# A change to a kernel

A Trainium2 kernel in raw Bass. Each change is traced through the code before it is run; then its result is given, and at the end why.

## The inputs

The reference program's inputs, by name, type and shape:

~~~text
x: float32 [8192, 128]
adj: float32 [8192, 8192]
L0_gnn_N: float32 [8192, 128]
L0_gnn_W_in: float32 [128, 128]
L0_gnn_b_in: float32 [128]
L0_gnn_g1: float32 [256]
L0_gnn_be1: float32 [256]
L0_gnn_W1: float32 [512, 256]
L0_gnn_b1: float32 [512]
L0_gnn_g2: float32 [512]
L0_gnn_be2: float32 [512]
L0_gnn_W2: float32 [128, 512]
L0_gnn_b2: float32 [128]
L1_gnn_weight: float32 [128, 128]
L1_gnn_bias: float32 [128]
~~~

## The kernel

This version passes the check below. Parts that the changes do not touch are left out, as marked.

~~~python
from contextlib import ExitStack
import concourse.bass as bass
from concourse import mybir
F32 = mybir.dt.float32
F32R = mybir.dt.float32r
ALU = mybir.AluOpType
ACT = mybir.ActivationFunctionType
P = 128
D = 128
NODES = 8192
H = 512
EPS = 1e-5
SLOPE = 0.01
BANK = 512
GROUP = 2048
GROUPS = NODES // GROUP
BANKS = GROUP // BANK
TILES = NODES // P
CHUNK = BANK // P
CHUNKS = NODES // BANK
RING = 4
TURNS = TILES // RING
KT = 2 * D // P
QT = H // P
HALF = GROUP // 2
HALVES = 2
PAIRS = 4
SPLIT = (1,)
NT_PIECE = 4
SCRATCH = 1024
def gnn_kernel(nc, adjT, x_rows, n_rows, nT, w_inT, b_in, g1, be1, w1T, b1, g2, be2, w2T, b2,
               weight, bias, out_rows):
    with ExitStack() as ctx:
        top = [-(-nc.sbuf_base // 64) * 64]
        def at(name, shape, dt=F32, offset=None):
            size = 4
            for n in shape[1:]:
                size *= n
            if offset is None:
                offset = top[0]
                top[0] += -(-size // 32) * 32
            return nc.alloc_sbuf_tensor_at(name, shape, dt, offset=offset)
        ring = at("ring", [P, RING, GROUP])
# ... lines 44 to 51 left out
        nTs = hid[:, :, 1, :]
        degacc = [hid[:, 4 * b:4 * b + 4, 2, :] for b in range(2)]
# ... lines 54 to 56 left out
        def x1_chunk(c):
            return hid[:, bass.ds(c, 1), 2, :].squeeze(1)
        def x1_tile(c, i):
            return hid[:, bass.ds(c, 1), 2, i * D:(i + 1) * D].squeeze(1)
        def x_tile(c, i):
            return hid[:, bass.ds(c, 1), 3, i * D:(i + 1) * D].squeeze(1)
        def ring_half(s, h):
            return ring[:, s, h * HALF:(h + 1) * HALF].rearrange("p (a b) -> p a b", b=BANK)
# ... lines 65 to 75 left out
        n_parts = at("n_parts", [P, 2, 2, BANK], F32R, offset=work + 20 * BANK)
# ... lines 77 to 85 left out
        g1_s = at("g1_s", [P, KT])
        be1_s = at("be1_s", [P, KT])
# ... lines 88 to 114 left out
        acc = ctx.enter_context(nc.psum_tensor("acc", [P, BANKS, BANK], F32))
        ps = [ctx.enter_context(nc.psum_tensor(f"ps{i}", [P, BANK], F32)) for i in range(4)]
        def sem(name):
            return ctx.enter_context(nc.semaphore(name))
        win_in, w_in_l, xn_in, stored = (
            sem(n) for n in ("win_in", "w_in_l", "xn_in", "stored"))
        x_in = [sem(f"x_in{i}") for i in range(4)]
        nT_in = [sem(f"nT_in{i}") for i in range(CHUNKS // NT_PIECE)]
        xn_first = [sem(f"xn_first{c}") for c in range(4)]
        adj_in = [sem(f"adj_in{s}") for s in range(RING)]
        const_ok, ident_ok = sem("const_ok"), sem("ident_ok")
        ln_part, ln_var, ln_rstd, ln_shift = sem("ln_part"), sem("ln_var"), sem("ln_rstd"), sem("ln_shift")
        rows_norm, rows_turned, turned_kept, mh_made, mh_kept = (
            sem(n) for n in ("rows_norm", "rows_turned", "turned_kept", "mh_made", "mh_kept"))
        staged, tile_summed, deg_added = sem("staged"), sem("tile_summed"), sem("deg_added")
        hi_staged, lo_staged, hi_split, lo_split = (
            sem(n) for n in ("hi_staged", "lo_staged", "hi_split", "lo_split"))
        m2n_kept, deg_made, deg_kept, bn1_seen = (
            sem(n) for n in ("m2n_kept", "deg_made", "deg_kept", "bn1_seen"))
        xn_made = sem("xn_made")
        dve_step, pool_step = sem("dve_step"), sem("pool_step")
        m2n_hi_ok, m2n_lo_ok, w1_hi_ok, w1_lo_ok, n_hi_ok, n_lo_ok, n_used = (
            sem(n) for n in ("m2n_hi_ok", "m2n_lo_ok", "w1_hi_ok", "w1_lo_ok", "n_hi_ok",
                             "n_lo_ok", "n_used"))
        bn_var, bn_rstd, shift_ok, cvec_made, scaled_ok = (
            sem(n) for n in ("bn_var", "bn_rstd", "shift_ok", "cvec_made", "scaled_ok"))
        z_made, z_biased, h_kept, h_seen = sem("z_made"), sem("z_biased"), sem("h_kept"), sem("h_seen")
        y_made, y_biased, y_kept, y_turned, x1_made = sem("y_made"), sem("y_biased"), sem("y_kept"), sem("y_turned"), sem("x1_made")
        deg_final, d_ok = sem("deg_final"), sem("d_ok")
        ln2_var, ln2_rstd, ln2_shift = sem("ln2_var"), sem("ln2_rstd"), sem("ln2_shift")
        rows2_norm, rows2_turned, turned2_kept, sup_made, hi_kept, lo_kept = (
            sem(n) for n in ("rows2_norm", "rows2_turned", "turned2_kept", "sup_made", "hi_kept", "lo_kept"))
        bias_added = sem("bias_added")
        staged2, split_hi, split_lo, half_summed = (
            sem(n) for n in ("staged2", "split_hi", "split_lo", "half_summed"))
        sum_kept, sum_turned, out_made = sem("sum_kept"), sem("sum_turned"), sem("out_made")
        PASS = GROUPS * TILES
        x_pieces = ((0, 2), (2, 4), (4, 10), (10, CHUNKS))
        def cols(t, n=1):
            return bass.ds(t, n)
        block = ctx.enter_context(nc.Block())
        @block.sync
        def _(sp):
            xr_d = x_rows.rearrange("p (c j) -> p c j", j=BANK)
            def load_x(i):
                a, b = x_pieces[i]
                sp.dma_start(xr[:, a:b, :], xr_d[:, a:b, :]).then_inc(x_in[i], 16)
            def load_tile(tile, s):
                sp.dma_start(ring[:, s, :], adjT[tile]).then_inc(adj_in[s], 16)
            load_x(0)
            sp.dma_start(w_in_s[:, :], w_inT).then_inc(win_in, 16)
            sp.dma_start(b_in_s[:, :], b_in.partition_broadcast(P)).then_inc(win_in, 16)
            load_tile(0, 0)
            load_x(1)
            load_tile(1, 1)
            load_tile(2, 2)
            load_x(2)
            load_tile(3, 3)
            def next_turn(k):
                for s in range(RING):
                    sp.wait_ge(tile_summed, RING * (k - 1) + s + 1)
                    sp.wait_ge(deg_added, RING * (k - 1) + s + 1)
                    load_tile(RING * k + s, s)
            next_turn(1)
            load_x(3)
            with sp.Fori(2, TURNS // 2) as k:
                next_turn(k)
            sp.dma_start(w1_s[:, :, :], w1T.rearrange("(k p) h -> p k h", p=P)).then_inc(w_in_l, 16)
            sp.dma_start(w2_s[:, :, :], w2T.rearrange("(k p) h -> p k h", p=P)).then_inc(w_in_l, 16)
            sp.dma_start(w_s[:, :], weight).then_inc(w_in_l, 16)
            sp.dma_start(bias_s[:, :], bias.partition_broadcast(P)).then_inc(w_in_l, 16)
            for dst, src in ((g1_s, g1), (be1_s, be1), (b1_s, b1), (g2_s, g2), (be2_s, be2), (b2_s, b2)):
                sp.dma_start(dst[:, :], src).then_inc(w_in_l, 16)
            with sp.Fori(TURNS // 2, TURNS) as k:
                next_turn(k)
            for i, a in enumerate(range(0, CHUNKS, NT_PIECE)):
                next_turn(TURNS + 2 * i)
                sp.dma_start(nTs[:, a:a + NT_PIECE, :], nT.rearrange("p (c j) -> p c j", j=BANK)[
                    :, a:a + NT_PIECE, :]).then_inc(nT_in[i], 16)
                next_turn(TURNS + 2 * i + 1)
            with sp.Fori(TURNS + 2 * CHUNKS // NT_PIECE, PASS // RING) as k:
                next_turn(k)
            for s in range(RING):
                sp.wait_ge(tile_summed, PASS - RING + s + 1)
                sp.wait_ge(deg_added, PASS - RING + s + 1)
                load_tile(s, s)
            for c in range(4):
                sp.wait_ge(y_made, c + 1)
                sp.dma_start(x1_chunk(c), xr_d[:, c, :]).then_inc(xn_first[c], 16)
                sp.dma_start(hid[:, c, 3, :], n_rows.rearrange("p (c j) -> p c j", j=BANK)[:, c, :])\
                    .then_inc(xn_first[c], 16)
            with sp.Fori(1, PASS // RING) as k:
                for s in range(RING):
                    sp.wait_ge(split_lo, HALVES * (RING * (k - 1) + s + 1))
                    load_tile(RING * k + s, s)
            with sp.Fori(0, CHUNKS) as c:
                sp.wait_ge(out_made, c + 1)
                sp.dma_start(out_rows.rearrange("p (c j) -> p c j", j=BANK)[:, bass.ds(c, 1), :].squeeze(1),
                             x1_chunk(c)).then_inc(stored, 16)
            sp.wait_ge(stored, 16 * CHUNKS)
        @block.gpsimd
        def _(pool):
            pool.memset(ident[:, :], 0.0).then_inc(const_ok, 1)
            pool.memset(ones[:, :], 1.0).then_inc(const_ok, 1)
            pool.memset(mhalf[:, :], -0.5).then_inc(const_ok, 1)
            pool.wait_ge(const_ok, 3)
            pool.affine_select(out=ident[:, :], in_=ident[:, :], compare_op=ALU.not_equal, fill=1.0,
                               base=0, pattern=[[-1, P]], channel_multiplier=1).then_inc(ident_ok, 1)
            def row_scales(c, var, rstd, shift):
                at4 = cols(CHUNK * c, CHUNK)
                pool.wait_ge(var, c + 1)
                pool.tensor_tensor(ln_rs[:, at4], ln_ve[:, at4], mhalf[:, :], ALU.pow).then_inc(rstd, 1)
                pool.wait_ge(rstd, c + 1)
                pool.tensor_tensor(ln_sh[:, at4], ln_neg[:, at4], ln_rs[:, at4], ALU.mult).then_inc(shift, 1)
            with pool.Fori(0, CHUNKS) as c:
                row_scales(c, ln_var, ln_rstd, ln_shift)
            for k in range(KT):
                pool.wait_ge(bn_var, k + 1)
                pool.tensor_tensor(bn_rs[:, k:k + 1], bn_ve[:, k:k + 1], mhalf[:, 0:1], ALU.pow).then_inc(bn_rstd, 1)
            pool.wait_ge(deg_final, 1)
            with pool.Fori(0, CHUNKS) as c:
                at4 = cols(CHUNK * c, CHUNK)
                pool.tensor_tensor(dinv[:, at4], deg[:, at4], mhalf[:, :], ALU.pow).then_inc(pool_step, 1)
            pool.wait_ge(bn_var, KT + 1)
            pool.tensor_tensor(bn_rs[:, :], bn_ve[:, :], mhalf[:, 0:QT], ALU.pow).then_inc(bn_rstd, 1)
            def add_rows(c):
                if isinstance(c, int) and c < 4:
                    pool.wait_ge(xn_first[c], 32)
                else:
                    pool.wait_ge(xn_in, 32 * (c - 3))
                pool.tensor_tensor(x1_chunk(c), x1_chunk(c), hid[:, cols(c), 3, :].squeeze(1),
                                   ALU.add).then_inc(xn_made, 1)
            add_rows(0)
            add_rows(1)
# ... lines 249 to 255 left out
            row_scales(CHUNKS - 1, ln2_var, ln2_rstd, ln2_shift)
            pool.wait_ge(rows2_norm, CHUNKS * CHUNK)
            with pool.Fori(0, CHUNKS) as c:
                for i in range(CHUNK):
                    pool.tensor_tensor(x1_tile(c, i), x1_tile(c, i), bias_s[:, :], ALU.add).then_inc(bias_added, 1)
        @block.scalar
        def _(act):
            def normalise(c, rows, shift, done, turned, tiles=CHUNK):
                act.wait_ge(shift, c + 1)
                if turned is not None:
                    act.wait_ge(turned, c)
                for i in range(CHUNK):
                    t = CHUNK * c + i
                    act.activation(hn[:, i, :], rows(c, i), ACT.Relu, bias=ln_sh[:, cols(t)],
                                   scale=ln_rs[:, cols(t)]).then_inc(done, 1)
            def mh_tile(t, s):
                return hid[:, cols(t), 0, s * D:(s + 1) * D].squeeze(1)
            def feed_tile(g, k, s, first=False):
                tile = TILES * g + RING * k + s
                if not first:
                    act.wait_ge(tile_summed, tile - RING + 1)
                if s not in SPLIT:
                    act.activation(stage[:, s, :], mh_tile(k, s), ACT.Copy).then_inc(staged, 1)
                    return
                act.activation(stage_hi[:, s, :], mh_tile(k, s), ACT.Copy).then_inc(hi_staged, 1)
                act.wait_ge(adj_in[s], 16 * (TURNS * g + k + 1))
                for h in range(HALVES):
                    act.activation(first_halves[h][0], ring_half(s, h), ACT.Copy).then_inc(hi_split, 1)
            def first_turn(k, first=False, ahead=True):
                act.wait_ge(mh_kept, k + 1)
                for s in range(RING):
                    feed_tile(0, k, s, first)
                    if s == 2 and ahead:
                        normalise(k + 2, x_tile, ln_shift, rows_norm, rows_turned)
            def keep_group(g):
                act.wait_ge(tile_summed, TILES * (g + 1))
                for j in range(BANKS):
                    act.activation(m2nT[:, bass.ds(GROUP * g + BANK * j, BANK)], acc[:, j, :],
                                   ACT.Copy).then_inc(m2n_kept, 1)
            normalise(0, x_tile, ln_shift, rows_norm, None)
# ... lines 296 to 302 left out
            def split_m2n(c):
                act.wait_ge(m2n_kept, c + 1)
                act.activation(parts[:, c, 3, :], m2nT[:, c * BANK:(c + 1) * BANK], ACT.Copy)\
                    .then_inc(m2n_hi_ok, 1)
            def split_w1(k):
                act.wait_ge(shift_ok, k + 1)
                act.activation(w1_parts[k][:, 0, :], w1_s[:, k, :], ACT.Copy,
                               scale=bn_s[:, k:k + 1]).then_inc(w1_hi_ok, 1)
            def split_n(c, b):
                if not isinstance(c, int) or c >= 2:
                    act.wait_ge(n_used, c - 1)
                act.activation(n_parts[:, b, 0, :], nTs[:, cols(c), :].squeeze(1), ACT.Copy).then_inc(n_hi_ok, 1)
            for g in range(1, GROUPS):
                feed_tile(g, 0, 0)
# ... lines 317 to 334 left out
            def keep_z(c):
                for q in range(QT):
                    act.wait_ge(z_made, QT * c + q + 1)
                    act.activation(hid[:, cols(c), q, :].squeeze(1), ps[q][:, :], ACT.Identity,
                                   bias=c1[:, q:q + 1]).then_inc(z_biased, 1)
# ... lines 340 to 344 left out
            keep_z(CHUNKS - 1)
            def keep_y(c, first=False):
                act.wait_ge(y_made, c + 1)
                if not first:
                    act.wait_ge(y_turned, c)
                act.activation(yT[:, :], ps[2][:, :], ACT.Identity, bias=c2[:, 0:1]).then_inc(y_biased, 1)
                if isinstance(c, int) and c < 4:
                    return
                act.wait_ge(xn_made, c)
                act.dma_start(x1_chunk(c), x_rows.rearrange("p (c j) -> p c j", j=BANK)[
                    :, cols(c), :].squeeze(1)).then_inc(xn_in, 16)
                act.dma_start(hid[:, cols(c), 3, :].squeeze(1), n_rows.rearrange("p (c j) -> p c j", j=BANK)[
                    :, cols(c), :].squeeze(1)).then_inc(xn_in, 16)
            def keep_hi(c):
                act.wait_ge(sup_made, c + 1)
                for i in range(CHUNK):
                    act.activation(parts[:, cols(c), 0, i * D:(i + 1) * D].squeeze(1),
                                   ps[3][:, i * D:(i + 1) * D], ACT.Copy,
                                   scale=dsc[:, cols(CHUNK * c + i)]).then_inc(hi_kept, 1)
            act.wait_ge(scaled_ok, 2)
            keep_y(0, first=True)
# ... lines 366 to 372 left out
            normalise(2, x1_tile, ln2_shift, rows2_norm, rows2_turned)
            def split_tile(g, k, s, first=False):
                tile = TILES * g + RING * k + s
                if not first:
                    act.wait_ge(half_summed, HALVES * (tile - RING + 1))
                for n, to in enumerate((stage_hi, stage_lo)):
                    act.activation(to[:, s, :], parts[:, cols(k), n, s * D:(s + 1) * D].squeeze(1).bitcast(F32),
                                   ACT.Copy).then_inc(staged2, 1)
                act.wait_ge(adj_in[s], 16 * (TURNS * (GROUPS + g) + k + 1))
                for h in range(HALVES):
                    pair = HALVES * (s % 2) + h
                    if not (first and s < 2):
                        act.wait_ge(half_summed, HALVES * tile + h - PAIRS + 1)
                    act.activation(halves[:, pair, 0], ring_half(s, h), ACT.Copy).then_inc(split_hi, 1)
            def made_turn(k, first=False, y=True, norm=True, support=True):
                act.wait_ge(lo_kept, CHUNK * (k + 1))
                split_tile(0, k, 0, first)
                if support:
                    keep_hi(k + 1)
                split_tile(0, k, 1, first)
                split_tile(0, k, 2, first)
                split_tile(0, k, 3, first)
                if y:
                    keep_y(k + 4)
                if norm:
                    normalise(k + 3, x1_tile, ln2_shift, rows2_norm, rows2_turned)
# ... lines 399 to 405 left out
            def keep_sums(g):
                act.wait_ge(half_summed, HALVES * TILES * (g + 1))
                for j in range(BANKS):
                    if g:
                        act.wait_ge(sum_turned, BANKS * (g - 1) + j + 1)
                    act.activation(sumT[:, j, :], acc[:, j, :], ACT.Copy).then_inc(sum_kept, 1)
# ... lines 412 to 421 left out
        def _(dve):
            steps = [0]
            def step(ins):
                steps[0] += 1
                ins.then_inc(dve_step, 1)
                dve.wait_ge(dve_step, steps[0])
            def plain():
                dve.wait_ge(const_ok, 3)
            def carry():
                dve.tensor_copy(tick[:, :], ones[:, :])
            def row_stats(c, rows, part, var, first=False):
                plain()
                for i in range(CHUNK):
                    last = dve.bn_stats(ln_bn[:, i, :], rows(c, i))
                last.then_inc(part, 1)
                dve.wait_ge(part, 3 * c + 1)
                carry()
                for i in range(CHUNK):
                    last = dve.bn_aggr(ln_mv[:, i, :], ln_bn[:, i, :])
                last.then_inc(part, 1)
                dve.wait_ge(part, 3 * c + 2)
                at4 = cols(CHUNK * c, CHUNK)
                dve.tensor_scalar(ln_neg[:, at4], ln_mv[:, :, 0], -1.0, None, ALU.mult).then_inc(part, 1)
                dve.tensor_scalar(ln_ve[:, at4], ln_mv[:, :, 1], EPS, None, ALU.add).then_inc(var, 1)
                dve.wait_ge(part, 3 * c + 3)
                dve.wait_ge(var, c + 1)
            def keep_turned(c):
                dve.wait_ge(rows_turned, c + 1)
                if not isinstance(c, int) or c:
                    dve.wait_ge(mh_made, c)
                dve.tensor_copy(hT[:, :], ps[0][:, :]).then_inc(turned_kept, 1)
            def keep_mh(c):
                dve.wait_ge(mh_made, c + 1)
                dve.tensor_tensor(hid[:, cols(c), 0, :].squeeze(1).rearrange("p (i d) -> p i d", d=D),
                                  ps[1][:, :].rearrange("p (i d) -> p i d", d=D),
                                  b_in_s[:, :].unsqueeze(1).broadcast_to([P, CHUNK, D]),
                                  ALU.add).then_inc(mh_kept, 1)
            def add_tile(g, k, s):
                tile, sums = TILES * g + RING * k + s, degacc[g % 2]
                dve.wait_ge(adj_in[s], 16 * (TURNS * g + k + 1))
                if isinstance(k, int) and k == 0 and s == 0:
                    if g >= 2:
                        dve.wait_ge(deg_made, g - 1)
                    dve.tensor_copy(sums, ring[:, s, :].rearrange("p (a b) -> p a b", b=BANK)).then_inc(deg_added, 1)
                else:
                    if s in SPLIT:
                        dve.wait_ge(hi_staged, TURNS * g + k + 1)
                        dve.tensor_tensor(stage_lo1[:, s, :], hid[:, cols(k), 0, s * D:(s + 1) * D].squeeze(1),
                                          stage_hi[:, s, :].bitcast(F32), ALU.subtract).then_inc(lo_staged, 1)
                        for h in range(HALVES):
                            dve.wait_ge(hi_split, HALVES * (TURNS * g + k) + h + 1)
                            dve.tensor_tensor(first_halves[h][1], ring_half(s, h),
                                              first_halves[h][0].bitcast(F32), ALU.subtract).then_inc(lo_split, 1)
                    dve.wait_ge(deg_added, tile)
                    dve.tensor_tensor(sums, sums, ring[:, s, :].rearrange("p (a b) -> p a b", b=BANK),
                                      ALU.add).then_inc(deg_added, 1)
            dve.wait_ge(x_in[0], 16)
            row_stats(0, x_tile, ln_part, ln_var)
            row_stats(1, x_tile, ln_part, ln_var)
            dve.wait_ge(win_in, 32)
            keep_turned(0)
            keep_mh(0)
            dve.wait_ge(x_in[1], 16)
            row_stats(2, x_tile, ln_part, ln_var)
            def first_turn(k, make=True, stats=True):
                if make:
                    keep_turned(k + 1)
                for s in range(RING):
                    add_tile(0, k, s)
                    if s == 1 and make:
                        keep_mh(k + 1)
                if stats:
                    row_stats(k + 3, x_tile, ln_part, ln_var)
            def keep_degrees(g):
                dve.wait_ge(deg_made, g + 1)
                dve.tensor_copy(deg[:, bass.ds(GROUP // P * g, GROUP // P)],
                                ps[2][:, 0:GROUP // P]).then_inc(deg_kept, 1)
            def m2n_stats(c):
                dve.wait_ge(m2n_kept, c + 1)
                dve.bn_stats(bn1_st[:, 1, c, :], m2nT[:, c * BANK:(c + 1) * BANK]).then_inc(bn1_seen, 1)
            def nT_stats(c):
                dve.bn_stats(bn1_st[:, 0, c, :], nTs[:, c, :]).then_inc(bn1_seen, 1)
            first_turn(0)
            dve.wait_ge(x_in[2], 16)
            with dve.Fori(1, x_pieces[3][0] - 3) as k:
                first_turn(k)
            dve.wait_ge(x_in[3], 16)
            with dve.Fori(x_pieces[3][0] - 3, CHUNKS - 3) as k:
                first_turn(k)
            first_turn(CHUNKS - 3, stats=False)
            first_turn(CHUNKS - 2, stats=False)
            first_turn(CHUNKS - 1, make=False, stats=False)
            def rest_of_m2n(c):
                dve.wait_ge(m2n_hi_ok, c + 1)
                dve.wait_ge(bn1_seen, (0 if c < BANKS else CHUNKS) + c + 1)
                dve.tensor_tensor(m2n_lo[:, c * BANK:(c + 1) * BANK], m2nT[:, c * BANK:(c + 1) * BANK],
                                  parts[:, c, 3, :].bitcast(F32), ALU.subtract).then_inc(m2n_lo_ok, 1)
            def rest_of_n(c, b):
                dve.wait_ge(n_hi_ok, c + 1)
                dve.tensor_tensor(n_parts[:, b, 1, :], nTs[:, cols(c), :].squeeze(1),
                                  n_parts[:, b, 0, :].bitcast(F32), ALU.subtract).then_inc(n_lo_ok, 1)
            def bn_moments(st, k, count):
                step(dve.bn_aggr(bn_mv[:, k, :], st[:, k, :, :].rearrange("p c s -> p (c s)")))
                dve.tensor_scalar(bn_ve[:, k:k + 1], bn_mv[:, k, 1:2], EPS, None, ALU.add).then_inc(count, 1)
            def bn_shift(k, gamma, beta, rstd):
                dve.wait_ge(bn_rstd, rstd)
                step(dve.tensor_tensor(bn_s[:, k], bn_rs[:, k], gamma[:, k], ALU.mult))
                step(dve.tensor_tensor(bn_ms[:, k], bn_mv[:, k, 0], bn_s[:, k], ALU.mult))
                dve.tensor_tensor(bn_t[:, k], beta[:, k], bn_ms[:, k], ALU.subtract).then_inc(shift_ok, 1)
            def rest_of_w1(k):
                dve.wait_ge(w1_hi_ok, k + 1)
                dve.scalar_tensor_tensor(out=w1_parts[k][:, 1, :], in0=w1_s[:, k, :], scalar=bn_s[:, k:k + 1],
                                         in1=w1_parts[k][:, 0, :].bitcast(F32), op0=ALU.mult,
                                         op1=ALU.subtract).then_inc(w1_lo_ok, 1)
            for g in range(1, GROUPS):
                for s in range(RING):
# ... lines 538 to 543 left out
                for k in range(2, 3 + CHUNKS // 2):
                    for s in range(RING):
                        add_tile(g, k, s)
                        if k == 2:
                            rest_of_m2n(BANKS * (g - 1) + s)
                        elif g == 1 and s % 2:
                            c = 2 * (k - 3) + s // 2
                            if c % NT_PIECE == 0:
                                dve.wait_ge(nT_in[c // NT_PIECE], 16)
                            nT_stats(c)
                if g == 2:
                    dve.wait_ge(w_in_l, 16 * 10)
                    dve.wait_ge(bn1_seen, CHUNKS + BANKS * 2)
                    bn_moments(bn1_st, 0, bn_var)
                    bn_shift(slice(0, 1), g1_s, be1_s, 1)
                with dve.Fori(3 + CHUNKS // 2, TURNS) as k:
                    for s in range(RING):
                        add_tile(g, k, s)
                if g == 2:
                    rest_of_w1(0)
            for c in range(2):
                rest_of_n(c, c)
            keep_degrees(GROUPS - 1)
            for j in range(BANKS):
                m2n_stats(BANKS * (GROUPS - 1) + j)
            dve.wait_ge(bn1_seen, 2 * CHUNKS)
            bn_moments(bn1_st, 1, bn_var)
            bn_shift(slice(1, 2), g1_s, be1_s, 2)
            rest_of_w1(1)
            dve.wait_ge(cvec_made, 1)
            dve.tensor_tensor(c1[:, :], acc[:, 0, 0:QT], b1_s[:, :], ALU.add).then_inc(scaled_ok, 1)
            for j in range(BANKS):
                rest_of_m2n(BANKS * (GROUPS - 1) + j)
            dve.wait_ge(deg_kept, GROUPS)
            step(dve.tensor_scalar(dzero[:, :], deg[:, :], 0.0, None, ALU.is_equal))
            dve.tensor_tensor(deg[:, :], deg[:, :], dzero[:, :], ALU.add).then_inc(deg_final, 1)
            def leaky(u):
                return dve.scalar_tensor_tensor(out=u, in0=u, scalar=SLOPE, in1=u, op0=ALU.mult, op1=ALU.max)
            def keep_h(c):
                for q in range(QT + 1):
                    if q < QT:
                        dve.wait_ge(z_biased, QT * c + q + 1)
                        leaky(hid[:, cols(c), q, :].squeeze(1)).then_inc(h_kept, 1)
                    if q:
                        plain()
                        dve.wait_ge(h_kept, QT * c + q)
                        dve.bn_stats(bn2_st[:, q - 1, cols(c), :].squeeze(1),
                                     hid[:, cols(c), q - 1, :].squeeze(1)).then_inc(h_seen, 1)
            with dve.Fori(0, CHUNKS - 3, 2) as c:
                for b in range(2):
                    keep_h(c + b)
                    rest_of_n(c + b + 2, b)
            keep_h(CHUNKS - 2)
            keep_h(CHUNKS - 1)
            dve.wait_ge(h_seen, CHUNKS * QT)
            for k in range(QT):
                last = dve.bn_aggr(bn_mv[:, k, :], bn2_st[:, k, :, :].rearrange("p c s -> p (c s)"))
            step(last)
            dve.tensor_scalar(bn_ve[:, :], bn_mv[:, :, 1], EPS, None, ALU.add).then_inc(bn_var, 1)
            bn_shift(slice(0, QT), g2_s, be2_s, KT + 1)
            dve.wait_ge(cvec_made, 2)
            step(dve.tensor_tensor(c2[:, :], acc[:, 0, 0:1], b2_s[:, :], ALU.add))
            for q in range(QT):
                last = dve.tensor_scalar(w2_s[:, q, :], w2_s[:, q, :], bn_s[:, q:q + 1], None, ALU.mult)
            last.then_inc(scaled_ok, 1)
            def leave_y(c):
                dve.wait_ge(y_biased, c + 1)
                leaky(yT[:, :]).then_inc(y_kept, 1)
            def make_x1(c):
                dve.wait_ge(xn_made, c + 1)
                dve.wait_ge(y_turned, c + 1)
                dve.tensor_tensor(x1_chunk(c), x1_chunk(c), ps[0][:, :], ALU.add).then_inc(x1_made, 1)
                plain()
                dve.wait_ge(x1_made, c + 1)
# ... lines 618 to 627 left out
                dve.tensor_scalar(ln_neg[:, at4], ln_mv[:, :, 0], -1.0, None, ALU.mult).then_inc(ln_part, 1)
                dve.tensor_scalar(ln_ve[:, at4], ln_mv[:, :, 1], EPS, None, ALU.add).then_inc(ln2_var, 1)
                dve.wait_ge(ln_part, 3 * (CHUNKS + c) + 3)
                dve.wait_ge(ln2_var, c + 1)
            def keep_turned2(c):
                dve.wait_ge(rows2_turned, c + 1)
                if not isinstance(c, int) or c:
                    dve.wait_ge(sup_made, c)
                dve.tensor_copy(hT[:, :], ps[1][:, :]).then_inc(turned2_kept, 1)
            def keep_lo(c):
                dve.wait_ge(hi_kept, CHUNK * (c + 1))
                for i in range(CHUNK):
                    dve.scalar_tensor_tensor(
                        out=parts[:, cols(c), 1, i * D:(i + 1) * D].squeeze(1),
                        in0=ps[3][:, i * D:(i + 1) * D], scalar=dsc[:, cols(CHUNK * c + i)],
                        in1=parts[:, cols(c), 0, i * D:(i + 1) * D].squeeze(1).bitcast(F32),
                        op0=ALU.mult, op1=ALU.subtract).then_inc(lo_kept, 1)
            leave_y(0)
            dve.wait_ge(pool_step, CHUNKS)
            step(dve.tensor_tensor(dzero[:, :], dinv[:, :], dzero[:, :], ALU.mult))
            dve.tensor_tensor(dsc[:, :], dinv[:, :], dzero[:, :], ALU.subtract).then_inc(d_ok, 1)
            dve.wait_ge(d_ok, 1)
            make_x1(0)
# ... lines 651 to 658 left out
            def rest_of_tile(g, k, s):
                tile = TILES * g + RING * k + s
                for h in range(HALVES):
                    pair = HALVES * (s % 2) + h
                    dve.wait_ge(split_hi, HALVES * tile + h + 1)
                    dve.tensor_tensor(halves[:, pair, 1], ring_half(s, h),
                                      halves[:, pair, 0].bitcast(F32), ALU.subtract).then_inc(split_lo, 1)
            def made_turn(k, y=True, x1=True, turned=True, support=True):
                rest_of_tile(0, k, 0)
# ... lines 668 to 678 left out
            def finish_chunk(c, j):
                dve.wait_ge(sum_turned, c + 1)
                for i in range(CHUNK):
                    last = dve.scalar_tensor_tensor(
                        out=x1_tile(c, i), in0=ps[j][:, i * D:(i + 1) * D], scalar=dsc[:, cols(CHUNK * c + i)],
                        in1=x1_tile(c, i), op0=ALU.mult, op1=ALU.add)
                last.then_inc(out_made, 1)
# ... lines 686 to 691 left out
            for g in range(1, GROUPS):
                rest_of_tile(g, 0, 0)
                rest_of_tile(g, 0, 1)
                if g == 1:
                    dve.wait_ge(bias_added, TILES)
                for s in range(RING):
                    rest_of_tile(g, (s + 2) // RING, (s + 2) % RING)
# ... lines 699 to 707 left out
        def _(pe):
            def turn_rows(c, kept, norm, to, done):
                pe.wait_ge(norm, CHUNK * (c + 1))
                if not isinstance(c, int) or c:
                    pe.wait_ge(kept, c)
                for i in range(CHUNK):
                    last = pe.transpose(to[:, i * D:(i + 1) * D], hn[:, i, :], ident[:, :])
                last.then_inc(done, 1)
            def make_mh(c):
                pe.wait_ge(turned_kept, c + 1)
                if not isinstance(c, int) or c:
                    pe.wait_ge(mh_kept, c)
                for i in range(CHUNK):
                    last = pe.matmul(ps[1][:, i * D:(i + 1) * D], hT[:, i * D:(i + 1) * D], w_in_s[:, :],
                                     start=True, stop=True)
                last.then_inc(mh_made, 1)
            def sum_tile(g, k, s, start=False, stop=False):
                tile, turn = TILES * g + RING * k + s, TURNS * g + k
                pe.wait_ge(adj_in[s], 16 * (turn + 1))
                if s in SPLIT:
                    pe.wait_ge(hi_staged, turn + 1)
                    pe.wait_ge(lo_staged, turn + 1)
                    for h, (hi, lo) in enumerate(first_halves):
                        pe.wait_ge(hi_split, HALVES * turn + h + 1)
                        for n, (w, a) in enumerate(((stage_hi, hi), (stage_lo1, hi), (stage_hi, lo))):
                            if n == 2:
                                pe.wait_ge(lo_split, HALVES * turn + h + 1)
                            for j in range(2):
                                last = pe.matmul(acc[:, 2 * h + j, :], w[:, s, :], a[:, j, :],
                                                 start=False, stop=False)
                    last.then_inc(tile_summed, 1)
                    return
                pe.wait_ge(staged, (RING - len(SPLIT)) * turn + s + 1 - sum(x < s for x in SPLIT))
                for j in range(BANKS):
                    if start and g:
                        pe.wait_ge(m2n_kept, BANKS * (g - 1) + j + 1)
                    last = pe.matmul(acc[:, j, :], stage[:, s, :], ring[:, s, j * BANK:(j + 1) * BANK],
                                     start=start, stop=stop)
                last.then_inc(tile_summed, 1)
            pe.wait_ge(ident_ok, 1)
            turn_rows(0, turned_kept, rows_norm, ps[0], rows_turned)
            pe.wait_ge(win_in, 32)
            make_mh(0)
            def first_turn(k, make=True, first=False, end=False):
                if make:
                    turn_rows(k + 1, turned_kept, rows_norm, ps[0], rows_turned)
                for s in range(RING):
                    sum_tile(0, k, s, start=first and s == 0, stop=end and s == RING - 1)
                    if s == 1 and make:
                        make_mh(k + 1)
            def make_degrees(g):
                pe.wait_ge(deg_added, TILES * (g + 1))
                if g:
                    pe.wait_ge(deg_kept, g)
                for i in range(GROUP // P):
                    last = pe.matmul(ps[2][:, i:i + 1],
                                     degacc[g % 2][:, i // CHUNK, i % CHUNK * P:(i % CHUNK + 1) * P],
                                     ones[:, :], start=True, stop=True)
                last.then_inc(deg_made, 1)
            first_turn(0, first=True)
            with pe.Fori(1, TURNS - 1) as k:
                first_turn(k)
            first_turn(TURNS - 1, make=False, end=True)
# ... lines 771 to 781 left out
            def add_z(c, q, k, hi, lo):
                w_hi, w_lo = (w1_parts[k][:, n, q * P:(q + 1) * P] for n in range(2))
                pe.matmul(ps[q][:, :], w_hi, hi, start=k == 0, stop=False)
                pe.matmul(ps[q][:, :], w_lo, hi, start=False, stop=False)
                return pe.matmul(ps[q][:, :], w_hi, lo, start=False, stop=k == KT - 1)
            def z_of_n(c, b, first=False):
                pe.wait_ge(n_lo_ok, c + 1)
                for q in range(QT):
                    if not first:
                        pe.wait_ge(z_biased, QT * (c - 1) + q + 1)
                    last = add_z(c, q, 0, n_parts[:, b, 0, :], n_parts[:, b, 1, :])
                last.then_inc(n_used, 1)
            def z_of_m2n(c):
                pe.wait_ge(m2n_lo_ok, c + 1)
                for q in range(QT):
                    add_z(c, q, 1, parts[:, cols(c), 3, :].squeeze(1),
                          m2n_lo[:, bass.ds(BANK * c, BANK)]).then_inc(z_made, 1)
            pe.wait_ge(w1_lo_ok, 1)
            pe.wait_ge(deg_kept, GROUPS)
            z_of_n(0, 0, first=True)
            pe.wait_ge(m2n_kept, CHUNKS)
# ... lines 803 to 820 left out
            pe.wait_ge(scaled_ok, 2)
            def make_y(c, first=False):
                if not first:
                    pe.wait_ge(y_biased, c)
                for q in range(QT):
                    last = pe.matmul(ps[2][:, :], w2_s[:, q, :], hid[:, cols(c), q, :].squeeze(1),
                                     start=q == 0, stop=q == QT - 1)
                last.then_inc(y_made, 1)
            def turn_y(c):
                pe.wait_ge(y_kept, c + 1)
                if not isinstance(c, int) or c:
                    pe.wait_ge(x1_made, c)
                for i in range(CHUNK):
                    last = pe.transpose(ps[0][:, i * D:(i + 1) * D], yT[:, i * P:(i + 1) * P], ident[:, :])
                last.then_inc(y_turned, 1)
            def make_support(c):
                pe.wait_ge(turned2_kept, c + 1)
                if not isinstance(c, int) or c:
                    pe.wait_ge(lo_kept, CHUNK * c)
                for i in range(CHUNK):
                    last = pe.matmul(ps[3][:, i * D:(i + 1) * D], hT[:, i * D:(i + 1) * D], w_s[:, :],
                                     start=True, stop=True)
                last.then_inc(sup_made, 1)
            def turn_rows2(c):
                turn_rows(c, turned2_kept, rows2_norm, ps[1], rows2_turned)
# ... lines 846 to 858 left out
            def sum_tile2(g, k, s, start=False, stop=False):
                tile = TILES * g + RING * k + s
                pe.wait_ge(staged2, 2 * tile + 2)
                for h in range(HALVES):
                    hi, lo = (halves[:, HALVES * (s % 2) + h, n] for n in range(2))
                    pe.wait_ge(split_hi, HALVES * tile + h + 1)
                    for n, (w, a) in enumerate(((stage_hi, hi), (stage_lo, hi), (stage_hi, lo))):
                        if n == 2:
                            pe.wait_ge(split_lo, HALVES * tile + h + 1)
                        for j in range(2):
                            if start and n == 0 and g:
# ... lines 870 to 873 left out
            def turn_sums(c, j):
                pe.wait_ge(sum_kept, c + 1)
                if c >= BANKS:
                    pe.wait_ge(out_made, c - BANKS + 1)
                for i in range(CHUNK):
                    last = pe.transpose(ps[j][:, i * D:(i + 1) * D], sumT[:, j, i * P:(i + 1) * P], ident[:, :])
                last.then_inc(sum_turned, 1)
# ... lines 881 to 911 left out
def kernel(x, adj, L0_gnn_N, L0_gnn_W_in, L0_gnn_b_in, L0_gnn_g1, L0_gnn_be1, L0_gnn_W1, L0_gnn_b1,
# ... lines 913 to 916 left out
    def rows(a):
        return np.ascontiguousarray(np.asarray(a).reshape(TILES, P, D).transpose(1, 0, 2).reshape(P, NODES))
    def columns(a):
        return np.ascontiguousarray(np.asarray(a).reshape(-1, P).T)
# ... lines 921 to 933 left out
    args = [nc.dram_tensor(name, a.shape, F32, kind="ExternalInput").ap() for name, a in arrays.items()]
    out_rows = nc.dram_tensor("out_rows", (P, NODES), F32, kind="ExternalOutput").ap()
# ... lines 936 to 940 left out
~~~

## The check

Each version is built for the chip and then run in the instruction-level simulator with its race detector on. The run must end, and the outputs must be finite and agree with the reference within bounds. A version can fail by a data race, a semaphore race, a deadlock, NaN or inf, wrong values, a read of memory that it has not written, or a refusal by the build. The simulator fills memory that was never written with NaN and refuses most reads of bytes that still belong to an earlier tile.

## Change 1, to the kernel above

~~~diff
--- before.py
+++ after.py
@@ -25,7 +25,8 @@
 HALF = GROUP // 2
 HALVES = 2
 PAIRS = 4
-SPLIT = (1,)
+SPLIT = (1, 3)
+SUMS = 3
 NT_PIECE = 4
 SCRATCH = 1024
 def gnn_kernel(nc, adjT, x_rows, n_rows, nT, w_inT, b_in, g1, be1, w1T, b1, g2, be2, w2T, b2,
@@ -129,6 +130,7 @@
         staged, tile_summed, deg_added = sem("staged"), sem("tile_summed"), sem("deg_added")
         hi_staged, lo_staged, hi_split, lo_split = (
             sem(n) for n in ("hi_staged", "lo_staged", "hi_split", "lo_split"))
+        parts_used, deg_added_p = sem("parts_used"), sem("deg_added_p")
         m2n_kept, deg_made, deg_kept, bn1_seen = (
             sem(n) for n in ("m2n_kept", "deg_made", "deg_kept", "bn1_seen"))
         xn_made = sem("xn_made")
@@ -150,6 +152,10 @@
         sum_kept, sum_turned, out_made = sem("sum_kept"), sem("sum_turned"), sem("out_made")
         PASS = GROUPS * TILES
         x_pieces = ((0, 2), (2, 4), (4, 10), (10, CHUNKS))
+        def split_tiles(turn, s):
+            return len(SPLIT) * turn + sum(x < s for x in SPLIT)
+        def ring_banks(s):
+            return ring[:, s, :].rearrange("p (a b) -> p a b", b=BANK)
         def cols(t, n=1):
             return bass.ds(t, n)
         block = ctx.enter_context(nc.Block())
@@ -174,6 +180,7 @@
                 for s in range(RING):
                     sp.wait_ge(tile_summed, RING * (k - 1) + s + 1)
                     sp.wait_ge(deg_added, RING * (k - 1) + s + 1)
+                    sp.wait_ge(deg_added_p, RING * (k - 1) + s + 1)
                     load_tile(RING * k + s, s)
             next_turn(1)
             load_x(3)
@@ -197,6 +204,7 @@
             for s in range(RING):
                 sp.wait_ge(tile_summed, PASS - RING + s + 1)
                 sp.wait_ge(deg_added, PASS - RING + s + 1)
+                sp.wait_ge(deg_added_p, PASS - RING + s + 1)
                 load_tile(s, s)
             for c in range(4):
                 sp.wait_ge(y_made, c + 1)
@@ -226,15 +234,56 @@
                 pool.tensor_tensor(ln_rs[:, at4], ln_ve[:, at4], mhalf[:, :], ALU.pow).then_inc(rstd, 1)
                 pool.wait_ge(rstd, c + 1)
                 pool.tensor_tensor(ln_sh[:, at4], ln_neg[:, at4], ln_rs[:, at4], ALU.mult).then_inc(shift, 1)
-            with pool.Fori(0, CHUNKS) as c:
-                row_scales(c, ln_var, ln_rstd, ln_shift)
-            for k in range(KT):
+            def add_tile(g, k, s):
+                turn, sums = TURNS * g + k, degacc[g % 2][:, SUMS:, :]
+                pool.wait_ge(adj_in[s], 16 * (turn + 1))
+                if isinstance(k, int) and k == 0 and s == 0:
+                    if g >= 2:
+                        pool.wait_ge(deg_made, g - 1)
+                    pool.tensor_copy(sums, ring_banks(s)[:, SUMS:, :]).then_inc(deg_added_p, 1)
+                else:
+                    pool.wait_ge(deg_added_p, RING * turn + s)
+                    pool.tensor_tensor(sums, sums, ring_banks(s)[:, SUMS:, :], ALU.add).then_inc(deg_added_p, 1)
+            def add_turn(g, k):
+                for s in range(RING):
+                    add_tile(g, k, s)
+            def bn1_rstd(k):
                 pool.wait_ge(bn_var, k + 1)
                 pool.tensor_tensor(bn_rs[:, k:k + 1], bn_ve[:, k:k + 1], mhalf[:, 0:1], ALU.pow).then_inc(bn_rstd, 1)
-            pool.wait_ge(deg_final, 1)
-            with pool.Fori(0, CHUNKS) as c:
+            def rest_of_n(c, b):
+                pool.wait_ge(n_hi_ok, c + 1)
+                pool.tensor_tensor(n_parts[:, b, 1, :], nTs[:, cols(c), :].squeeze(1),
+                                   n_parts[:, b, 0, :].bitcast(F32), ALU.subtract).then_inc(n_lo_ok, 1)
+            def degree_powers(c):
                 at4 = cols(CHUNK * c, CHUNK)
                 pool.tensor_tensor(dinv[:, at4], deg[:, at4], mhalf[:, :], ALU.pow).then_inc(pool_step, 1)
+            row_scales(0, ln_var, ln_rstd, ln_shift)
+            row_scales(1, ln_var, ln_rstd, ln_shift)
+            row_scales(2, ln_var, ln_rstd, ln_shift)
+            add_turn(0, 0)
+            with pool.Fori(1, TURNS - 2) as k:
+                row_scales(k + 2, ln_var, ln_rstd, ln_shift)
+                add_turn(0, k)
+            add_turn(0, TURNS - 2)
+            add_turn(0, TURNS - 1)
+            for g in range(1, GROUPS):
+                add_turn(g, 0)
+                with pool.Fori(1, 3 + CHUNKS // 2) as k:
+                    add_turn(g, k)
+                if g == 2:
+                    bn1_rstd(0)
+                with pool.Fori(3 + CHUNKS // 2, TURNS) as k:
+                    add_turn(g, k)
+            for c in range(2):
+                rest_of_n(c, c)
+            bn1_rstd(1)
+            pool.wait_ge(deg_final, 1)
+            with pool.Fori(0, CHUNKS - 3, 2) as c:
+                for b in range(2):
+                    rest_of_n(c + b + 2, b)
+                    degree_powers(c + b)
+            degree_powers(CHUNKS - 2)
+            degree_powers(CHUNKS - 1)
             pool.wait_ge(bn_var, KT + 1)
             pool.tensor_tensor(bn_rs[:, :], bn_ve[:, :], mhalf[:, 0:QT], ALU.pow).then_inc(bn_rstd, 1)
             def add_rows(c):
@@ -280,6 +329,8 @@
                 act.activation(stage_hi[:, s, :], mh_tile(k, s), ACT.Copy).then_inc(hi_staged, 1)
                 act.wait_ge(adj_in[s], 16 * (TURNS * g + k + 1))
                 for h in range(HALVES):
+                    if not (first and s == SPLIT[0]):
+                        act.wait_ge(parts_used, HALVES * (split_tiles(TURNS * g + k, s) - 1) + h + 1)
                     act.activation(first_halves[h][0], ring_half(s, h), ACT.Copy).then_inc(hi_split, 1)
             def first_turn(k, first=False, ahead=True):
                 act.wait_ge(mh_kept, k + 1)
@@ -457,24 +508,24 @@
                                   b_in_s[:, :].unsqueeze(1).broadcast_to([P, CHUNK, D]),
                                   ALU.add).then_inc(mh_kept, 1)
             def add_tile(g, k, s):
-                tile, sums = TILES * g + RING * k + s, degacc[g % 2]
+                tile, sums = TILES * g + RING * k + s, degacc[g % 2][:, :SUMS, :]
                 dve.wait_ge(adj_in[s], 16 * (TURNS * g + k + 1))
                 if isinstance(k, int) and k == 0 and s == 0:
                     if g >= 2:
                         dve.wait_ge(deg_made, g - 1)
-                    dve.tensor_copy(sums, ring[:, s, :].rearrange("p (a b) -> p a b", b=BANK)).then_inc(deg_added, 1)
+                    dve.tensor_copy(sums, ring_banks(s)[:, :SUMS, :]).then_inc(deg_added, 1)
                 else:
                     if s in SPLIT:
-                        dve.wait_ge(hi_staged, TURNS * g + k + 1)
+                        n_split = split_tiles(TURNS * g + k, s)
+                        dve.wait_ge(hi_staged, n_split + 1)
                         dve.tensor_tensor(stage_lo1[:, s, :], hid[:, cols(k), 0, s * D:(s + 1) * D].squeeze(1),
                                           stage_hi[:, s, :].bitcast(F32), ALU.subtract).then_inc(lo_staged, 1)
                         for h in range(HALVES):
-                            dve.wait_ge(hi_split, HALVES * (TURNS * g + k) + h + 1)
+                            dve.wait_ge(hi_split, HALVES * n_split + h + 1)
                             dve.tensor_tensor(first_halves[h][1], ring_half(s, h),
                                               first_halves[h][0].bitcast(F32), ALU.subtract).then_inc(lo_split, 1)
                     dve.wait_ge(deg_added, tile)
-                    dve.tensor_tensor(sums, sums, ring[:, s, :].rearrange("p (a b) -> p a b", b=BANK),
-                                      ALU.add).then_inc(deg_added, 1)
+                    dve.tensor_tensor(sums, sums, ring_banks(s)[:, :SUMS, :], ALU.add).then_inc(deg_added, 1)
             dve.wait_ge(x_in[0], 16)
             row_stats(0, x_tile, ln_part, ln_var)
             row_stats(1, x_tile, ln_part, ln_var)
@@ -516,10 +567,6 @@
                 dve.wait_ge(bn1_seen, (0 if c < BANKS else CHUNKS) + c + 1)
                 dve.tensor_tensor(m2n_lo[:, c * BANK:(c + 1) * BANK], m2nT[:, c * BANK:(c + 1) * BANK],
                                   parts[:, c, 3, :].bitcast(F32), ALU.subtract).then_inc(m2n_lo_ok, 1)
-            def rest_of_n(c, b):
-                dve.wait_ge(n_hi_ok, c + 1)
-                dve.tensor_tensor(n_parts[:, b, 1, :], nTs[:, cols(c), :].squeeze(1),
-                                  n_parts[:, b, 0, :].bitcast(F32), ALU.subtract).then_inc(n_lo_ok, 1)
             def bn_moments(st, k, count):
                 step(dve.bn_aggr(bn_mv[:, k, :], st[:, k, :, :].rearrange("p c s -> p (c s)")))
                 dve.tensor_scalar(bn_ve[:, k:k + 1], bn_mv[:, k, 1:2], EPS, None, ALU.add).then_inc(count, 1)
@@ -555,14 +602,15 @@
                     dve.wait_ge(w_in_l, 16 * 10)
                     dve.wait_ge(bn1_seen, CHUNKS + BANKS * 2)
                     bn_moments(bn1_st, 0, bn_var)
-                    bn_shift(slice(0, 1), g1_s, be1_s, 1)
-                with dve.Fori(3 + CHUNKS // 2, TURNS) as k:
+                with dve.Fori(3 + CHUNKS // 2, TURNS - 1) as k:
                     for s in range(RING):
                         add_tile(g, k, s)
                 if g == 2:
+                    bn_shift(slice(0, 1), g1_s, be1_s, 1)
+                for s in range(RING):
+                    add_tile(g, TURNS - 1, s)
+                if g == 2:
                     rest_of_w1(0)
-            for c in range(2):
-                rest_of_n(c, c)
             keep_degrees(GROUPS - 1)
             for j in range(BANKS):
                 m2n_stats(BANKS * (GROUPS - 1) + j)
@@ -592,7 +640,6 @@
             with dve.Fori(0, CHUNKS - 3, 2) as c:
                 for b in range(2):
                     keep_h(c + b)
-                    rest_of_n(c + b + 2, b)
             keep_h(CHUNKS - 2)
             keep_h(CHUNKS - 1)
             dve.wait_ge(h_seen, CHUNKS * QT)
@@ -725,17 +772,19 @@
                 tile, turn = TILES * g + RING * k + s, TURNS * g + k
                 pe.wait_ge(adj_in[s], 16 * (turn + 1))
                 if s in SPLIT:
-                    pe.wait_ge(hi_staged, turn + 1)
-                    pe.wait_ge(lo_staged, turn + 1)
+                    n_split = split_tiles(turn, s)
+                    pe.wait_ge(hi_staged, n_split + 1)
+                    pe.wait_ge(lo_staged, n_split + 1)
                     for h, (hi, lo) in enumerate(first_halves):
-                        pe.wait_ge(hi_split, HALVES * turn + h + 1)
+                        pe.wait_ge(hi_split, HALVES * n_split + h + 1)
                         for n, (w, a) in enumerate(((stage_hi, hi), (stage_lo1, hi), (stage_hi, lo))):
                             if n == 2:
-                                pe.wait_ge(lo_split, HALVES * turn + h + 1)
+                                pe.wait_ge(lo_split, HALVES * n_split + h + 1)
                             for j in range(2):
                                 last = pe.matmul(acc[:, 2 * h + j, :], w[:, s, :], a[:, j, :],
-                                                 start=False, stop=False)
-                    last.then_inc(tile_summed, 1)
+                                                 start=False, stop=stop and n == 2)
+                        last.then_inc(parts_used, 1)
+                    pe.nop().then_inc(tile_summed, 1)
                     return
                 pe.wait_ge(staged, (RING - len(SPLIT)) * turn + s + 1 - sum(x < s for x in SPLIT))
                 for j in range(BANKS):
@@ -757,6 +806,7 @@
                         make_mh(k + 1)
             def make_degrees(g):
                 pe.wait_ge(deg_added, TILES * (g + 1))
+                pe.wait_ge(deg_added_p, TILES * (g + 1))
                 if g:
                     pe.wait_ge(deg_kept, g)
                 for i in range(GROUP // P):
~~~

### Trace

1. The diff, in order.
   - Constants: `SPLIT` becomes (1, 3); `SUMS = 3` is new.
   - Semaphores: `parts_used` and `deg_added_p` are new. Helpers `split_tiles` and `ring_banks` are new.
   - SP: two reload paths of `ring` also wait on `deg_added_p`.
   - Pool: sums bank 3 of `degacc`, does `rest_of_n`, and interleaves `row_scales`, `bn1_rstd` and `degree_powers`.
   - ACT: `feed_tile` waits on `parts_used` before writing `first_halves[h][0]`.
   - DVE: sums banks 0..2, uses new split counts, loses `rest_of_n`, and moves `bn_shift` of k=0.
   - PE: new split counts, `stop` reaches split tiles, `parts_used` is raised per half, and `pe.nop().then_inc(tile_summed, 1)` replaces the increment on the matmul. `make_degrees` also waits on `deg_added_p`.

2. Split counts. `split_tiles(turn, s)` = 2·turn + (0 for s=1, 1 for s=3). Turn 0 gives 0 and 1, turn 7 gives 14 and 15, turn 63 gives 126 and 127. ACT raises `hi_staged` once and `hi_split` twice per split tile, and DVE raises `lo_staged` once and `lo_split` twice. The waits n+1 and 2n+h+1 match. The `staged` wait is 2·turn + s + 1 − sum: s=0 gives 2·turn+1, s=2 gives 2·turn+2. Both match the two non-split tiles per turn.

3. Does reuse of `first_halves` hold? For tile n, half h, ACT waits `parts_used` ≥ 2(n−1)+h+1. Tile 3 (n=1) waits 1, then 2, which are the halves of tile 1. Turn 7, s=3 (n=15) waits 29, 30. The last (n=127) waits 253, 254. Only tile 1 skips the wait, having no predecessor. The increment sits on the last matmul of the `(stage_hi, lo)` pair, after both reads of hi. DVE writes lo only after `hi_split`, so it is covered too.

4. Pool sums. `degacc[g % 2][:, 3:, :]` and DVE's `[:, :3, :]` are disjoint. First tile: a copy raises `deg_added_p` to 1; tile 1 waits 1; turn 7, s=2 waits 30; the last tile waits 255. g ≥ 2 waits `deg_made` ≥ g−1 before reusing a buffer. `make_degrees` waits for both counts at 64(g+1), and SP waits for both before overwriting a ring slot. All operands are SBUF, legal for Pool. Each same-engine read of `sums` waits for its own earlier write.

5. Pool order against DVE. `row_scales` 0, 1, 2 precede turn 0; k=1..13 gives 3..15, sixteen in all. At k=1 Pool needs `ln_var` ≥ 4, raised by `row_stats(3)` at the end of DVE's `first_turn(0)`. ACT needs `ln_shift` ≥ 4 within turn 1, which follows. No cycle appears.

6. `bn1_rstd(0)` waits `bn_var` ≥ 1 after Pool's turn 10 of g=2. DVE raises it after its own turn 10 and goes on to turns 11..14 before waiting for `bn_rstd`. ACT's place for `split_w1(0)` is in left-out lines, so the moved `bn_shift` cannot be checked against it.

7. `rest_of_n` on Pool: chunks 0, 1, then c+b+2 for c=0..12 gives 2..15. `degree_powers` runs 0..13 in the loop and then 14, 15, so `pool_step` reaches 16. `n_hi_ok` orders `n_parts[:, b, 0, :]`, and ACT's `n_used` wait covers reuse of buffer b. Before chunk 2 Pool waits `deg_final`. DVE gives that after `cvec_made` ≥ 1, `rest_of_m2n` and `deg_kept`, none of which visibly needs `n_lo_ok` of chunk 2. The removed DVE calls took only the `n_hi_ok` wait with them.

8. PSUM flags. Tile 0 still starts the groups; tile 63 (s=3) is now split, and `stop and n == 2` ends banks 0..3, each on its final matmul. That closes.

9. Does the nop order what `tile_summed` guards? The old line put the increment on the last matmul. The Trainium skill's PSUM page states that a nop is a sequencer instruction, that the sequencer waits only for earlier instructions to be dispatched, and that an increment on a trailing nop is no completion signal. So `tile_summed` for tiles 1 and 3 of each turn may rise while their matmuls, and earlier ones, still run. Each waiter needs its own test.

10. ACT's stage buffers. Before writing `stage_hi[:, 1, :]` for tile 5 ACT waits `tile_summed` ≥ 2, possibly early. ACT had already waited `parts_used` ≥ 2 while feeding tile 3, so tile 1 was complete. Writing `stage[:, 0, :]` for tile 4 follows that same wait, and matmuls complete in program order, so tile 0 is finished. Tile 6 follows tile 5's wait on tile 3's halves, so tile 2 is finished. Tile 7 follows tile 5's wait on tile 3. These accesses are covered by `parts_used`.

11. SP's ring reload. Slot 0 of turn 1 waits `tile_summed` ≥ 1, `deg_added` ≥ 1 and `deg_added_p` ≥ 1. Tile 0's matmuls read `ring[:, 0, ...]` directly. Tile 1's nop can deliver the 1 while tile 0's matmuls are queued: between them PE waits only for `adj_in[1]` and for ACT and DVE splits. The DVE and Pool counts say nothing of PE. The DMA can then overwrite a slot being read. For split slots the ring is read only by ACT, DVE and Pool, and those reads are covered through `hi_split`, `deg_added` and `deg_added_p`.

12. `keep_group(g)` waits `tile_summed` ≥ 64(g+1), then reads `acc[:, j, :]`. For g=0 the 64th increment is tile 63's nop, issued after matmuls writing `acc` banks 2 and 3. ACT's last visible `parts_used` wait while feeding tile 63 is for tile 61. Tile 63's own count is not awaited in the printed lines, so the read and the in-flight writes have no completion edge. Before the change tile 63 was non-split and its last matmul carried the increment, so this fault is new and recurs in every group.

13. The same mix makes a count ambiguous: `tile_summed` ≥ 1 can be met by tile 0's matmul or tile 1's nop. That is a semaphore race too, if the detector orders engine completion apart from the sequencer.

14. A further unseen place: ACT's order of `feed_tile(g, 0, 3)` and `keep_group(g-1)` is left out. It is not counted.

15. Weighing. Counts, Pool arithmetic and buffer reuse close. The nop leaves the ring reload and the accumulator read without a completion edge. The memory conflict is the main consequence, with the semaphore ambiguity second. The doubt is whether the simulator completes a PE nop only after earlier matmuls; if so, the version would pass. The forecast is a data race.

Verdict before the run: it fails with a data race (chance of passing: 42 in 100).

### Result

The version failed with a semaphore race.

~~~text
SemaphoreRace: PE (I-5632) increments semaphore 132:tile_summed from 1 to 2 and is not ordered after SP (I-116)'s wait for it >= 1, which can be met by PE (I-5612) (incremented it to 1) and also by this update: on hardware the wait may pass after either.
~~~

## Trying a fix

Step 13 found it, with step 9 giving the mechanism: SP (I-116) waits for `tile_summed` >= 1, PE (I-5612) supplies 1, and tile 1's nop, PE (I-5632), raises 1 to 2 without completion order. The count needs to ride on the last matmul.

~~~diff
--- before.py
+++ after.py
@@ -331,5 +331,8 @@
                 for h in range(HALVES):
                     if not (first and s == SPLIT[0]):
-                        act.wait_ge(parts_used, HALVES * (split_tiles(TURNS * g + k, s) - 1) + h + 1)
+                        if h == 0:
+                            act.wait_ge(parts_used, split_tiles(TURNS * g + k, s))
+                        else:
+                            act.wait_ge(tile_summed, tile - RING // len(SPLIT) + 1)
                     act.activation(first_halves[h][0], ring_half(s, h), ACT.Copy).then_inc(hi_split, 1)
             def first_turn(k, first=False, ahead=True):
@@ -784,6 +787,7 @@
                                 last = pe.matmul(acc[:, 2 * h + j, :], w[:, s, :], a[:, j, :],
                                                  start=False, stop=stop and n == 2)
-                        last.then_inc(parts_used, 1)
-                    pe.nop().then_inc(tile_summed, 1)
+                        if h == 0:
+                            last.then_inc(parts_used, 1)
+                    last.then_inc(tile_summed, 1)
                     return
                 pe.wait_ge(staged, (RING - len(SPLIT)) * turn + s + 1 - sum(x < s for x in SPLIT))
~~~

Every `tile_summed` increment is again on a final matmul. `parts_used` now counts first halves: tile 3 waits for 1, tile 5 for 2. Second halves wait for the preceding split tile: tile 3 for `tile_summed` 2, tile 5 for 4. These are the former dependencies, so no new cycle arises. The remaining risk is a hidden fault, likely in left-out buffer placement or ACT's order around the moved `bn_shift`. Chance of passing: 80 in 100.

The patched version passed the check.

The run confirms that the race is gone and shows no second fault; the patched version was not run on a chip. The patch cures the fault: the nop is removed and `tile_summed` rises on the last matmul of half 1. It gives up only the separate `parts_used` count for second halves; the same matmul still releases them. The hunks were not tested apart. The forecast's remaining risk rested on left-out lines; no such fault showed.

## Why change 1 failed

The message applies this rule: an increment that a wait for at least a count did not count, but that could also meet it, must be ordered after the wait, or after the increments that the wait counted. Tile 1's nop was ordered after neither SP's wait for 1 nor the completion of tile 0's last matmul, which supplied the 1. Before the change, each tile's last matmul carried its own increment, and matmuls complete in program order, so the first count always came from tile 0.

The consequence on hardware, which was not run: the DMA could overwrite `ring[:, 0, :]` while tile 0's matmuls read it.

The trace in hindsight. The trace reached the cause, but step 15 ranked it wrongly. Step 13 had the exact pair: "`tile_summed` ≥ 1 can be met by tile 0's matmul or tile 1's nop." Step 15 then called the memory conflict "the main consequence, with the semaphore ambiguity second", without testing which is met first. The printed code showed the ambiguity at SP's very first `tile_summed` wait, so the forecast should have been a semaphore race.

Step 15's doubt that a PE nop might complete only after earlier matmuls also weighed too much, since step 9 had already cited the PSUM page against it; the chance of 42 was too high.

Step 12's fault, `keep_group` reading `acc` on a count ended by tile 63's nop, is not shown by the failing run. The patched version does not have it, because that increment now sits on tile 63's last matmul.

To carry over. When a change moves a shared counter's increment from a matmul to a trailing nop, check each lower-threshold wait on that counter: the nop's update may meet it before the earlier matmul's does. Unless that update is ordered after the wait, or after the increments that the wait counted, it is a semaphore race, whether or not memory is also in conflict.
